# A change to a kernel

A Trainium2 kernel in raw Bass. Each change is traced through the code before it is run; then its result is given, and at the end why.

## The inputs

From the reference program:

~~~python
kernel_name = 'mk_recurrent_d1_jaxref_r4_8a5df0'
~~~

The reference program's inputs, by name, type and shape:

~~~text
L0_attn_hidden_states: float32 [8, 512, 512]
L0_attn_Wqkv_w: float32 [4096, 512]
L0_attn_Wqkv_b: float32 [4096]
L0_attn_lambda_q1: float32 [128]
L0_attn_lambda_k1: float32 [128]
L0_attn_lambda_q2: float32 [128]
L0_attn_lambda_k2: float32 [128]
L0_attn_subln_w: float32 [256]
L0_attn_out_w: float32 [512, 2048]
L0_attn_out_b: float32 [512]
L0_ffn_weight: float32 [512, 512]
L0_ffn_bias: float32 [512]
~~~

## The kernel

This version passes the check below. Parts that the changes do not touch are left out, as marked.

~~~python
import math
from contextlib import ExitStack
import concourse.bass as bass
from concourse import mybir
F32 = mybir.dt.float32
F16 = mybir.dt.float16
BF16 = mybir.dt.bfloat16
I32 = mybir.dt.int32
ALU = mybir.AluOpType
ACT = mybir.ActivationFunctionType
AX = mybir.AxisListType
MAX_REDUCE = bass.bass_isa.ReduceOp.max
P = 128
B, S, HID = 8, 512, 512
NT = S // P
NC = HID // P
G = 4
CH = 4096
D = 128
E = 2 * D
QC, KC, VC = 0, 16, 24
OC = 16
STEPS = 8
NS = G * STEPS
# ... lines 25 to 30 stand in the diff
SQ_SCALE = 2.0 ** -4 / ON_SCALE
MASKED = -2.0 ** 126
ROUND = (22 << 23) + (1 << 22)
QUANT = 6
QLINKS = 5
PREP = 2 + QUANT
# ... lines 37 to 39 left out
def schedule(has_prev, has_next):
    steps = [[] for _ in range(NS)]
    for g in (1, 2, 3):
        for s in range(STEPS):
            kind, j = PROJ[s]
            steps[(g - 1) * STEPS + s].append((kind, g, j))
    for k in range(NT):
        if has_prev:
            steps[2 * k + 1].append(("out", 0, k))
# ... lines 49 to 54 stand in the diff
        steps[last + 1] += [("xT", 0, 2), ("xT", 0, 3)]
        at = [2, 2, 3, 4, 5, 6, 6, 7]
        for s, (kind, j) in zip(at, PROJ):
            steps[last + s].append((kind, 0, j))
    else:
        for k in range(NT - 1):
            steps[3 * STEPS + 2 * k + 3].append(("last", 0, k))
    return steps
# ... lines 63 to 74 stand in the diff
        looped = not isinstance(b, int)
        keep = eng.snap if looped else (lambda v: v)
        self.step0 = keep(b * NS)
# ... lines 78 to 83 left out
        self.blk0 = keep(b * NT)
        self.steps = schedule(has_prev, has_next)
        self.order = [t for s in self.steps for t in s]
        self.first = [sum(map(len, self.steps[:s])) for s in range(NS)]
    def fill(self, kind, g, j):
        if kind in ("q", "k", "v") and g == 0 and self is not None:
            return self.fill0 + (PROJ.index((kind, j)) - len(PROJ))
        return self.fill0 + self.order.index((kind, g, j))
def build(nc, x_d, wqkv_d, bqkv_d, lq1_d, lk1_d, lq2_d, lk2_d, sub_d, ow_d, ob_d, fw_d, fb_d, out_d):
    x_v = x_d.rearrange("b (k p) h -> b p k h", p=P)
    out_v = out_d.rearrange("b (k p) h -> b p k h", p=P)
    ctx = ExitStack()
    with ctx:
        def sb(name, shape, dt):
            return ctx.enter_context(nc.sbuf_tensor(name, shape, dt))
        def sem(name):
            return ctx.enter_context(nc.semaphore(name))
        wqkv = sb("wqkv", [P, 2, NC, CH], F16)
        wout = sb("wout", [P, 2, OC, HID], F16)
        wffn = sb("wffn", [P, NC, HID], BF16)
        xT = sb("xT", [P, 2, NC, S], F16)
        heads = sb("heads", [P, 8192], F32)
        qkv = sb("qkv", [P, 8192], F32)
# ... lines 107 to 111 left out
        xin = sb("xin", [P, NT, HID], F32)
        aq = sb("aq", [P, NT, HID], BF16)
        aqT = sb("aqT", [P, NC, P], BF16)
        gate = sb("gate", [P, NT, HID], F32)
        t1 = sb("t1", [P, HID], F32)
        t2 = sb("t2", [P, HID], F32)
        pp = sb("pp", [P, 2, S], F32)
# ... lines 119 to 125 left out
        ident = sb("ident", [P, P], F32)
        identb = sb("identb", [P, P], BF16)
        mask = sb("mask", [P, P], F32)
        vbias = sb("vbias", [P, G, E], F32)
        obias = sb("obias", [P, HID], F32)
        fbias = sb("fbias", [P, HID], F32)
        bnat = t1[0:34, 0:P]
        bT = sb("bT", [P, 34], F32)
        amax = sb("amax", [P, G, 8], F32)
        babs = sb("babs", [P, G, 8], F32)
        bgrp = sb("bgrp", [P, G, 8], F32)
        bound = sb("bound", [P, G, 8], F32)
        scl = sb("scl", [P, G, 8], F32)
        bsc = sb("bsc", [P, G, 8], F32)
        ssc = sb("ssc", [P, 16], F32)
        small = sb("small", [P, 64], F32)
        neglam, sigma, cout = small[:, 0:1], small[:, 1:2], small[:, 2:3]
        eg = small[:, 4:8]
        subs = small[:, 8:10]
# ... lines 145 to 150 stand in the diff
        negmax = sb("negmax", [P, 2], F32)
        ebias = sb("ebias", [P, 2], F32)
        psum_l = sb("psum_l", [P, 2, 2], F32)
# ... lines 154 to 160 left out
        ps = ctx.enter_context(nc.psum_tensor("ps", [P, 8, 512], F32))
# ... lines 162 to 167 left out
        ld_lam = sem("ld_lam")
        ld_bias = sem("ld_bias")
        ld_w = [sem(f"ld_w{n}") for n in range(16)]
        ld_ow = [sem(f"ld_ow{n}") for n in range(8)]
        ld_fw = sem("ld_fw")
        ld_x = sem("ld_x")
        ld_res = sem("ld_res")
# ... lines 175 to 180 stand in the diff
        su_exp = sem("su_exp")
        su_bT = sem("su_bT")
        su_pe = sem("su_pe")
        su_hi = sem("su_hi")
        su_free = sem("su_free")
# ... lines 186 to 207 left out
        fill_done = sem("fill_done")
        fill_hi = sem("fill_hi")
        fill_free = sem("fill_free")
# ... lines 211 to 221 left out
        xn_done = sem("xn_done")
# ... lines 223 to 226 left out
        q_done = sem("q_done")
        block = ctx.enter_context(nc.Block())
        def wait(eng, s, value):
# ... lines 230 to 238 stand in the diff
        def chunk_of(kind, g, j):
            return {"q": QC + 4 * g, "k": KC + 2 * g, "v": VC + 2 * g}[kind] + j
        def scol(kind, g, j):
# ... lines 242 to 249 left out
        @block.sync
        def _(sp):
            sp.dma_start(bnat[0:32, :], bqkv_d.rearrange("(c p) -> c p", p=P)).then_inc(ld_small, 16)
# ... lines 253 to 264 stand in the diff
            sp.dma_start(fbias[:], fb_d.partition_broadcast(P)).then_inc(ld_bias, 16)
# ... lines 266 to 277 stand in the diff
                wait(sp, summed, blk0 + k + 1)
# ... lines 279 to 285 stand in the diff
                    for k in range(NT):
                        store(part.b - 1, k, part.blk0 - NT)
            batches(sp, body)
            for k in range(NT):
                store(B - 1, k, (B - 1) * NT)
            sp.wait_ge(res_free, 16 + 16 * B * NT)
        @block.tensor
        def _(pe):
            mm, tr = nc.tensor.matmul, nc.tensor.transpose
# ... lines 295 to 301 left out
            def fill(part, kind, g, j, n, parity):
                wait(pe, fill_free, n - 1)
                bank = fbank[parity]
# ... lines 305 to 309 left out
                elif kind == "v":
                    c = chunk_of(kind, g, 0)
                    ch = slice(c * P, (c + 2) * P)
                    for half in range(2):
                        tok = slice((2 * j + half) * P, (2 * j + half + 1) * P)
                        last = split3(bank[:, half * E:(half + 1) * E],
                                      [((xT[:, 0, a, tok], xT[:, 1, a, tok]), (wqkv[:, 0, a, ch], wqkv[:, 1, a, ch]))
                                       for a in range(NC)])
# ... lines 318 to 327 stand in the diff
                else:
                    tok = slice(j * P, (j + 1) * P)
                    last = split3(bank, [((oT[:, 0, c, tok], oT[:, 1, c, tok]), (wout[:, 0, c, :], wout[:, 1, c, :]))
                                         for c in range(OC)])
                last.then_inc(fill_done, 1)
# ... lines 333 to 352 left out
            def attend(g, s, step):
                i = s // 2
                wait(pe, pT_hi, step + 1)
                wait(pe, pT_lo, step + 1)
                wait(pe, on_done, step - 1)
                v = vv[g % 2]
# ... lines 359 to 400 stand in the diff
                for s in range(NS):
                    g, r = s // STEPS, s % STEPS
                    step = part.step0 + s
# ... lines 404 to 417 left out
                    for a, (kind, gg, j) in enumerate(part.steps[s]):
                        local = part.first[s] + a
                        if kind == "xT":
                            wait(pe, xn_done, part.blk0 + (NT + j + 1))
                        elif kind == "k" and gg == 0 and j == 0:
# ... lines 423 to 428 stand in the diff
                            wait(pe, oT_lo, part.pair0 + (G - 1) * NT + j + 1)
                        elif kind == "out":
                            wait(pe, oT_lo, part.pair0 - (NT - j - 1))
                        fill(part, kind, gg, j, part.fill0 + local, local % 2)
# ... lines 433 to 444 left out
            for k in range(NT - 1, NT):
                wait(pe, oT_lo, (B - 1) * (NS // 2) + (G - 1) * NT + k + 1)
                n = len(PROLOGUE) + FILLS_0 + (B - 2) * FILLS_B + len(sum(schedule(True, False), []))
                fill(None, "out", 0, k, n, n % 2)
        @block.scalar
        def _(act):
# ... lines 451 to 480 stand in the diff
                    act.wait_ge(fill_done, n + 1)
                    run(dst(kind, g, j, 0), bank, ACT.Identity, bias=bsc[:, g, scol(kind, g, j):scol(kind, g, j) + 1])\
                        .then_inc(fill_hi, 1)
                elif kind == "xT":
                    act.wait_ge(fill_done, n + 1)
                    run(xT[:, 0, :, j * P:(j + 1) * P], bank.rearrange("p (a n) -> p a n", a=NC),
                        ACT.Copy, scale=X_SCALE).then_inc(fill_hi, 1)
                elif kind == "v":
                    act.wait_ge(fill_free, n + 1)
                    run(vv[g % 2][:, 0, 2 * j:2 * j + 2, :], v32[:], ACT.Copy).then_inc(v_hi, 1)
                elif kind == "ffn":
                    act.wait_ge(fill_free, n + 1)
                    run(t2[:], t1[:], ACT.Tanh, scale=0.5).then_inc(tanh_done, 1)
            def exps(g, s, step):
# ... lines 495 to 497 left out
                for m, done in ((1, exp2_done), (0, exp_done)):
                    c = 4 * g + 2 * (s % 2) + m
                    run(pp[:, m, 0:w], sc_ps[:, m, 0:w], ACT.Exp, bias=ebias[:, m:m + 1],
                        scale=ssc[:, c:c + 1], accum_out=psum_l[:, s % 2, m:m + 1]).then_inc(done, 1)
            def normalised(s, step):
                wait(act, norm_done, step + 1)
                run(on[:, s % 2, :], o_ps[s % 2], ACT.Copy, scale=norm[:, 2:3]).then_inc(on_done, 1)
            def heads_hi(g, i, pair):
# ... lines 506 to 513 stand in the diff
                for s in range(NS):
                    g, r = s // STEPS, s % STEPS
# ... lines 516 to 518 left out
                    run(pT[:, 0, 0:w], pT_ps[:, 0:w], ACT.Copy, scale=sigma).then_inc(pT_hi, 1)
# ... lines 520 to 535 left out
        def _(dve):
            ts, tt, stt = nc.vector.tensor_scalar, nc.vector.tensor_tensor, nc.vector.scalar_tensor_tensor
            links = [0]
            def link(ins):
                links[0] += 1
                ins.then_inc(su_link, 1)
                dve.wait_ge(su_link, links[0])
            def power_scale(out, value, power):
                link(ts(value, value, 2.0 ** -30, None, ALU.max))
                link(ts(value.bitcast(I32), value.bitcast(I32), EXP_MASK, None, ALU.bitwise_and))
                link(ts(out.bitcast(I32), value.bitcast(I32), -1.0, float((254 + power) << 23), ALU.mult, ALU.add))
            def quantise(op, src, out, n, base):
                def blk(v):
                    return v.rearrange("p (a n) -> p a n", n=32)
                def wide(v):
                    return v.unsqueeze(2).broadcast_to([P, 16, 32])
                bits = am[:].bitcast(I32)
                if op == 0:
                    ts(q1[:].bitcast(I32), src.bitcast(I32), EXP_MASK, None, ALU.bitwise_and).then_inc(q_link, 1)
                elif op == 1:
                    nc.vector.tensor_reduce(out=am[:, 0, :], in_=blk(src), axis=AX.X, op=ALU.max,
                                            apply_absolute_value=True).then_inc(q_link, 1)
                elif op == 2:
                    wait(dve, q_link, base + 2)
                    ts(bits[:, 1, :], bits[:, 0, :], EXP_MASK, None, ALU.bitwise_and).then_inc(q_link, 1)
                    wait(dve, q_link, base + 3)
                    ts(bits[:, 2, :], bits[:, 1, :], float(ROUND - (2 << 23)), None, ALU.add).then_inc(q_link, 1)
                elif op == 3:
                    wait(dve, q_link, base + 4)
                    stt(out=blk(q1[:].bitcast(I32)), in0=blk(q1[:].bitcast(I32)), scalar=float(ROUND),
                        in1=wide(bits[:, 2, :]), op0=ALU.add, op1=ALU.max).then_inc(step_done, 1)
                elif op == 4:
                    wait(dve, round_done, n + 1)
                    stt(out=blk(q2[:]), in0=wide(am[:, 1, :]), scalar=1.5, in1=blk(q2[:]), op0=ALU.mult,
                        op1=ALU.min).then_inc(q_link, 1)
                else:
                    wait(dve, q_link, base + 5)
                    stt(out=blk(out), in0=wide(am[:, 1, :]), scalar=-1.5, in1=blk(q2[:]), op0=ALU.mult,
                        op1=ALU.max).then_inc(q_done, 1)
            dve.wait_ge(su_bT, 1)
            link(nc.vector.tensor_copy(bT[:], ps[:, 7, 0:34]))
            for c0, c1, col in ((KC, 8, 0), (QC, 16, 2), (VC, 8, 6)):
                last = nc.vector.tensor_copy(bgrp[:, :, col:col + c1 // G],
# ... lines 579 to 592 stand in the diff
                link(tt(v6, v6, v7, ALU.max))
# ... lines 594 to 612 stand in the diff
                          pp[:, 0, (2 * m + 1) * D:(2 * m + 2) * D], ALU.mult)
# ... lines 614 to 682 stand in the diff
                        wait(dve, ld_x, loaded)
                    nc.vector.bn_stats(stats[:], xin[:, k, :]).then_inc(stat1, 1)
                elif op == 1:
                    wait(dve, stat1, n + 1)
                    nc.vector.memset(apart, 0.0)
                    nc.vector.bn_aggr(mv[:], stats[:]).then_inc(stat2, 1)
                else:
                    if op == 2:
                        wait(dve, xn_done, n + 1)
                        if k == 0:
                            wait(dve, res_free, 16 * (n - NT + 1))
                    quantise(op - 2, xin[:, k, :], aq[:, k, :], n + NT, base)
            def fill(kind, g, j, n, parity, nhi, nv, nout):
                bank = fbank[parity]
                if kind in ("q", "k"):
                    dve.wait_ge(fill_hi, nhi + 1)
                    c = scol(kind, g, j)
                    stt(out=dst(kind, g, j, 1), in0=bank, scalar=bsc[:, g, c:c + 1], in1=dst(kind, g, j, 0),
                        op0=ALU.add, op1=ALU.subtract).then_inc(fill_free, 1)
                elif kind == "xT":
                    dve.wait_ge(fill_hi, nhi + 1)
                    tok = slice(j * P, (j + 1) * P)
                    stt(out=xT[:, 1, :, tok], in0=bank.rearrange("p (a n) -> p a n", a=NC), scalar=X_SCALE,
                        in1=xT[:, 0, :, tok], op0=ALU.mult, op1=ALU.subtract).then_inc(fill_free, 1)
                elif kind == "v":
                    dve.wait_ge(fill_done, n + 1)
                    wait(dve, v_lo, nv)
                    tt(v32[:], bank.rearrange("p (a e) -> p a e", a=2),
                       vbias[:, g, :].unsqueeze(1).broadcast_to([P, 2, E]), ALU.add).then_inc(fill_free, 1)
# ... lines 712 to 717 stand in the diff
                    tt(t1[:], bank, fbias[:], ALU.add).then_inc(fill_free, 1)
                else:
                    dve.wait_ge(fill_done, n + 1)
                    wait(dve, res_free, nout)
                    stt(out=res[:], in0=bank, scalar=cout, in1=obias[:], op0=ALU.mult, op1=ALU.add)\
                        .then_inc(fill_free, 1)
# ... lines 724 to 740 left out
            def combine(s, step):
# ... lines 742 to 747 left out
                ts(coef[:, 1:2], l[:, 0:1], coef[:, 0:1], neglam, ALU.mult, ALU.mult).then_inc(coef_done, 1)
                wait(dve, coef_done, step + 1)
                stt(out=pp[:, 0, 0:w], in0=pp[:, 1, 0:w], scalar=coef[:, 1:2], in1=pp[:, 0, 0:w],
                    op0=ALU.mult, op1=ALU.add).then_inc(comb_done, 1)
            def heads_lo(g, i, pair):
                wait(dve, oT_hi, pair + 1)
# ... lines 754 to 767 stand in the diff
                looped = not isinstance(part.b, int)
# ... lines 769 to 774 stand in the diff
                gates = []
                for s in range(NS):
                    g, r = s // STEPS, s % STEPS
                    step = part.step0 + s
# ... lines 779 to 813 left out
        def _(pool):
            pt = nc.gpsimd.tensor_tensor
            for m in (ident, identb, mask):
                nc.gpsimd.memset(m[:], 0.0).then_inc(consts, 1)
            pool.wait_ge(consts, 3)
            for m in (ident, identb):
                nc.gpsimd.affine_select(out=m[:], in_=m[:], compare_op=ALU.not_equal, fill=1.0, base=0,
# ... lines 821 to 827 stand in the diff
                wait(pool, q_added, n + 1)
                pt(q2[:], q2[:], q1[:], ALU.subtract).then_inc(round_done, 1)
            def root(n):
                wait(pool, stat2, n + 1)
                pt(rstd[:, 0:1], mv[:, 1:2], eps, ALU.add).then_inc(veps, 1)
                wait(pool, veps, n + 1)
                pt(rstd[:, 1:2], rstd[:, 0:1], minushalf, ALU.pow).then_inc(rstd_done, 1)
            def normalise(k, n):
                pt(xin[:, k, :], xin[:, k, :], mv[:, 0:1].broadcast_to([P, HID]), ALU.subtract).then_inc(centred, 1)
# ... lines 837 to 859 stand in the diff
                pt(res[:], res[:], gate[:, k, :], ALU.mult).then_inc(gated, 1)
                wait(pool, gated, n + 1)
                wait(pool, ld_res, (n + 1) * 16)
                pt(res[:], res[:], xres[:], ALU.add).then_inc(summed, 1)
            def body(part):
                nv = 0
# ... lines 866 to 871 stand in the diff
                            root(part.blk0 + (NT + k))
                        elif at == 1:
                            normalise(k, part.blk0 + (NT + k))
                        elif at == 3:
# ... lines 876 to 901 left out
def kernel(**inputs):
# ... lines 903 to 908 left out
    for name in _INS:
        a = _np.ascontiguousarray(inputs[name])
        arrays[f"in_{name}"] = a
        args.append(nc.dram_tensor(f"in_{name}", a.shape, _mybir.dt.from_np(a.dtype), kind="ExternalInput").ap())
    args.append(nc.dram_tensor("out_x", (B, S, HID), F32, kind="ExternalOutput").ap())
# ... lines 914 to 916 left out
~~~

## The check

Each version is built for the chip and then run in the instruction-level simulator with its race detector on. The run must end, and the outputs must be finite and agree with the reference within bounds. A version can fail by a data race, a semaphore race, a deadlock, NaN or inf, wrong values, a read of memory that it has not written, or a refusal by the build. The simulator fills memory that was never written with NaN and refuses most reads of bytes that still belong to an earlier tile. The race detector takes semaphore waits and drains, with what follows from them, as order. Queue order serves between TensorE's matmuls and transposes, except in the row-tile case below; on another engine it does not order a compute instruction's write after an earlier compute instruction's read, whatever the distance. It also counts as data races, when nothing orders them, two engines on one PSUM bank and 32-partition quadrant, reads included; two matmuls from different row tiles of one tiling mode into one bank and quadrant; and two Pool instructions in which different Q7 cores both read or both write the same 16 partitions, the cores being counted from each operand's start partition. A wait on an engine's compute instruction covers its earlier compute instructions. Most reads of SBUF or PSUM bytes last written under another tensor's name are refused, padding included.

## Change 1, to the kernel above

~~~diff
--- before.py
+++ after.py
@@ -25,6 +25,7 @@
 LAYER = 1
 LAMBDA_INIT = 0.8 - 0.6 * math.exp(-0.3 * LAYER)
 EPS = 1e-5
+HID_ROOT = math.sqrt(HID) * 1.001
 EXP_MASK = 0x7F800000
 X_SCALE = 16.0
 ON_SCALE = 2.0 ** 11
@@ -49,6 +50,9 @@
         first = STEPS if has_next else 3 * STEPS
         steps[first + 2 * k].append(("aT", 0, k))
         steps[first + 2 * k + 1].append(("ffn", 0, k))
+    if not has_prev:
+        for k in range(NT):
+            steps[2 * k + 2].insert(0, ("wT", 0, k))
     if has_next:
         last = 3 * STEPS
         steps[last] += [("xT", 0, 0), ("xT", 0, 1)]
@@ -63,12 +67,27 @@
 def prep_share(s, slot):
     return [(k, op) for k in range(NT) for op in range(PREP)
             if PREP_AT[op] == (s - FIRST_PREP - PREP_STEPS * k, slot)]
+def weight_share(s, slot):
+    at = {(0, 0): (0, 1), (0, 1): (2,), (0, 2): (3,), (1, 2): (4, 5)}
+    return [(s // 2, op) for op in at.get((s % 2, slot), ())] if s < 2 * NT else []
 PROLOGUE = [("xT", 0, k) for k in range(NT)] + [(kind, 0, j) for kind, j in PROJ]
 FILLS_0 = sum(map(len, schedule(False, True)))
 FILLS_B = sum(map(len, schedule(True, True)))
 assert len(PROLOGUE) % 2 == 0 and FILLS_0 % 2 == 0 and FILLS_B % 2 == 0
 HI_B = sum(t[0] in ("q", "k", "xT") for s in schedule(True, True) for t in s)
 HI_PRO = sum(t[0] in ("q", "k", "xT") for t in PROLOGUE)
+WB = 2 * NC * G
+OB = OC * HID // 512
+SETUP_BANKS = 6
+def setup_order():
+    order = [("w", n) for n in range(8)] + [("fill", i) for i in range(NT)]
+    i = NT
+    for n in range(8, WB):
+        order.append(("w", n))
+        if n % 3 == 1:
+            order.append(("fill", i))
+            i += 1
+    return order + [("fill", m) for m in range(i, len(PROLOGUE))] + [("o", n) for n in range(OB)]
 class Part:
     def __init__(self, eng, b, has_prev=True, has_next=True):
         self.b, self.prev, self.next = b, has_prev, has_next
@@ -145,6 +164,8 @@
         minushalf = small[:, 10:11]
         eps = small[:, 11:12]
         apart = small[:, 40:41]
+        half = small[:, 41:42]
+        root_hid = small[:, 42:43]
         oamax = small[:, 12:20]
         lamv = small[:, 24:32]
         otmp = small[:, 32:40]
@@ -175,6 +196,8 @@
         res_free = sem("res_free")
         consts = sem("consts")
         su_link = sem("su_link")
+        su_pool = sem("su_pool")
+        su_sq = sem("su_sq")
         su_req = sem("su_req")
         su_red = sem("su_red")
         su_scale = sem("su_scale")
@@ -230,9 +253,12 @@
             if isinstance(value, int) and value <= 0:
                 return
             eng.wait_ge(s, value)
-        def slot(n):
-            base = heads if n < 8 else qkv
-            return base[:, (n % 8) * 1024:(n % 8 + 1) * 1024].rearrange("p (a n) -> p a n", a=2)
+        def slot(kind, n):
+            t = n if kind == "w" else n + 4
+            base = qkv if t < 8 else heads
+            return base[:, (t % 8) * 1024:(t % 8 + 1) * 1024].rearrange("p (a n) -> p a n", a=2)
+        def setup_bank(m):
+            return ps[:, 2 + m % SETUP_BANKS, :]
         def tile_chunk(n):
             g, kind = n // 4, n % 4
             return [KC + 2 * g, QC + 4 * g, QC + 4 * g + 2, VC + 2 * g][kind]
@@ -253,12 +279,13 @@
             sp.dma_start(bnat[32:34, :], sub_d.rearrange("(c p) -> c p", p=P)).then_inc(ld_small, 16)
             def load_w(n):
                 c = tile_chunk(n)
-                sp.dma_start(slot(n), wqkv_d[c * P:(c + 2) * P, :].rearrange("(a p) h -> p a h", p=P))\
+                sp.dma_start(slot("w", n), wqkv_d[c * P:(c + 2) * P, :].rearrange("(a p) h -> p a h", p=P))\
                   .then_inc(ld_w[n], 16)
+            sp.dma_start(xin[:], x_v[0]).then_inc(ld_x, 16)
+            for n, v in enumerate((lq1_d, lk1_d, lq2_d, lk2_d)):
+                sp.dma_start(pp[:, 0, n * D:(n + 1) * D], v.partition_broadcast(P)).then_inc(ld_lam, 16)
             for n in range(4):
                 load_w(n)
-            for n, v in enumerate((lq1_d, lk1_d, lq2_d, lk2_d)):
-                sp.dma_start(pp[:, 0, n * D:(n + 1) * D], v.partition_broadcast(P)).then_inc(ld_lam, 16)
             sp.dma_start(vbias[:].rearrange("p g e -> p (g e)"),
                          bqkv_d[VC * P:CH].partition_broadcast(P)).then_inc(ld_bias, 16)
             sp.dma_start(obias[:], ob_d.partition_broadcast(P)).then_inc(ld_bias, 16)
@@ -266,12 +293,11 @@
             for n in range(4, 16):
                 load_w(n)
             sp.dma_start(gate[:], fw_d.rearrange("(k p) h -> p k h", p=P)).then_inc(ld_fw, 16)
-            sp.dma_start(xin[:], x_v[0]).then_inc(ld_x, 16)
             for n in range(8):
-                sp.wait_ge(su_req, n // 4 + 2)
-                sp.wait_ge(su_pe, 2 * (n + 1))
+                sp.wait_ge(su_sq, n // 4 + 2)
+                sp.wait_ge(su_pe, 2 * (n + 5))
                 nb, half = n // 2, n % 2
-                sp.dma_start(slot(n), ow_d[nb * P:(nb + 1) * P, half * 1024:(half + 1) * 1024]
+                sp.dma_start(slot("o", n), ow_d[nb * P:(nb + 1) * P, half * 1024:(half + 1) * 1024]
                              .rearrange("p (a n) -> p a n", a=2)).then_inc(ld_ow[n], 16)
             def store(part, k, blk0):
                 sp.dma_start(xres[:], x_v[part, :, k, :]).then_inc(ld_res, 16)
@@ -279,7 +305,7 @@
                 sp.dma_start(out_v[part, :, k, :], res[:]).then_inc(res_free, 16)
             def body(part):
                 wait(sp, fill_done, part.fill0 - len(PROJ))
-                wait(sp, q_done, part.blk0 + (NT + NT))
+                wait(sp, q_done, part.blk0 + (NT + NT) if part.prev else NT)
                 if part.next:
                     sp.dma_start(xin[:], x_v[part.b + 1]).then_inc(ld_x, 16)
                 if part.prev:
@@ -318,10 +344,10 @@
                 elif kind == "xT":
                     for a in range(NC):
                         last = tr(bank[:, a * P:(a + 1) * P], xin[:, j, a * P:(a + 1) * P], ident[:])
-                elif kind == "aT":
-                    half = bank.bitcast(BF16)
+                elif kind in ("aT", "wT"):
+                    src = aq[:, j, :] if kind == "aT" else gate[:, j, :].bitcast(BF16)
                     for a in range(NC):
-                        last = tr(half[:, a * P:(a + 1) * P], aq[:, j, a * P:(a + 1) * P], identb[:])
+                        last = tr(bank.bitcast(BF16)[:, a * P:(a + 1) * P], src[:, a * P:(a + 1) * P], identb[:])
                 elif kind == "ffn":
                     for a in range(NC):
                         last = mm(bank, aqT[:, a, :], wffn[:, a, :], start=a == 0, stop=a == NC - 1)
@@ -359,42 +385,26 @@
                 split3(o_ps[s % 2], [((pT[:, 0, k * P:(k + 1) * P], pT[:, 1, k * P:(k + 1) * P]),
                                       (v[:, 0, k, :], v[:, 1, k, :])) for k in range(i + 1)])\
                     .then_inc(pv_done, 1)
-            pe.wait_ge(consts, 6)
+            pe.wait_ge(consts, 10)
             pe.wait_ge(ld_small, 32)
             tr(ps[:, 7, 0:34], bnat, ident[0:34, 0:34]).then_inc(su_bT, 1)
             pe.wait_ge(su_link, 1)
-            n = 0
-            for t in range(16):
-                pe.wait_ge(ld_w[t], 16)
-                for a in range(2):
-                    wait(pe, su_free, n - 7)
-                    for c in range(NC):
-                        last = tr(ps[:, n % 8, c * P:(c + 1) * P], slot(t)[:, a, c * P:(c + 1) * P], ident[:])
-                    last.then_inc(su_pe, 1)
-                    n += 1
-            for k in range(NT):
-                pe.wait_ge(q_done, k + 1)
-                wait(pe, su_free, n - 7)
-                half = ps[:, n % 8, :].bitcast(BF16)
-                for c in range(NC):
-                    last = tr(half[:, c * P:(c + 1) * P], aq[:, k, c * P:(c + 1) * P], identb[:])
+            for kind, n in setup_order():
+                if kind == "fill":
+                    if n < NT:
+                        pe.wait_ge(xn_done, n + 1)
+                    elif n == NT:
+                        pe.wait_ge(fill_free, NT)
+                        pe.wait_ge(su_free, 8)
+                    fill(None, *PROLOGUE[n], n, n % 2)
+                    continue
+                m = n + (WB if kind == "o" else 0)
+                pe.wait_ge((ld_w if kind == "w" else ld_ow)[n // 2], 16)
+                wait(pe, su_free, m - (SETUP_BANKS - 1))
+                for c in range(4):
+                    last = tr(setup_bank(m)[:, c * P:(c + 1) * P], slot(kind, n // 2)[:, n % 2, c * P:(c + 1) * P], ident[:])
                 last.then_inc(su_pe, 1)
-                n += 1
-            for t in range(8):
-                pe.wait_ge(ld_ow[t], 16)
-                for a in range(2):
-                    wait(pe, su_free, n - 7)
-                    for c in range(4):
-                        last = tr(ps[:, n % 8, c * P:(c + 1) * P], slot(t)[:, a, c * P:(c + 1) * P], ident[:])
-                    last.then_inc(su_pe, 1)
-                    n += 1
-            pe.wait_ge(su_free, n)
-            for n, (kind, g, j) in enumerate(PROLOGUE):
-                if kind == "xT":
-                    pe.wait_ge(xn_done, j + 1)
-                elif n == NT:
-                    pe.wait_ge(fill_free, NT)
-                fill(None, kind, g, j, n, n % 2)
+            pe.wait_ge(su_free, WB + OB)
             pe.wait_ge(fill_free, len(PROLOGUE) - 4)
             scores(0, 0, 0)
             def body(part):
@@ -423,6 +433,8 @@
                             wait(pe, fill_free, part.fill0 + (part.order.index(("xT", 0, NT - 1)) + 1))
                         elif kind == "aT":
                             wait(pe, q_done, part.blk0 + (NT + j + 1))
+                        elif kind == "wT":
+                            wait(pe, q_done, NT + j + 1)
                         elif kind == "ffn":
                             wait(pe, fill_free, part.fill("aT", 0, j) + 1)
                         elif kind == "last":
@@ -451,30 +463,38 @@
             run = nc.scalar.activation
             act.wait_ge(su_req, 1)
             run(lamv[:, 2:4], lamv[:, 0:2], ACT.Exp).then_inc(su_exp, 1)
-            n = 0
-            hi = 0
-            for t in range(16):
-                g, kind = t // 4, t % 4
-                act.wait_ge(su_scale, g + 1)
-                for a in range(2):
-                    act.wait_ge(su_pe, n + 1)
-                    c = tile_chunk(t) + a
-                    run(wqkv[:, 0, :, c * P:(c + 1) * P], ps[:, n % 8, :].rearrange("p (a n) -> p a n", a=NC),
-                        ACT.Copy, scale=scl[:, g, 2 * kind + a:2 * kind + a + 1]).then_inc(su_hi, 1)
-                    n += 1
-            n += NT
-            act.wait_ge(su_scale, G + 1)
-            for t in range(8):
-                nb, half = t // 2, t % 2
-                for a in range(2):
-                    act.wait_ge(su_pe, n + 1)
-                    v = ps[:, n % 8, :].rearrange("p (c e n) -> p e c n", c=2, e=2)
-                    c0 = half * 8 + a * 4
-                    w = wout[:, 0, c0:c0 + 4, nb * P:(nb + 1) * P].rearrange("p (c e) n -> p e c n", e=2)
-                    for e in range(2):
-                        last = run(w[:, e], v[:, e], ACT.Copy, scale=subs[:, e:e + 1])
-                    last.then_inc(su_hi, 1)
-                    n += 1
+            def squares(g):
+                for t in range(4 * g, 4 * g + 4):
+                    act.wait_ge(ld_w[t], 16)
+                    for a in range(2):
+                        c = tile_chunk(t) + a
+                        last = run(wqkv[:, 0, :, c * P:(c + 1) * P], slot("w", t)[:, a, :].rearrange("p (a n) -> p a n", a=NC),
+                                   ACT.Square, accum_out=amax[:, g, 2 * (t % 4) + a:2 * (t % 4) + a + 1])
+                last.then_inc(su_sq, 1)
+            def w_high(n):
+                t, a = n // 2, n % 2
+                act.wait_ge(su_scale, t // 4 + 1)
+                act.wait_ge(su_pe, n + 1)
+                c, col = tile_chunk(t) + a, 2 * (t % 4) + a
+                run(wqkv[:, 0, :, c * P:(c + 1) * P], setup_bank(n).rearrange("p (a n) -> p a n", a=NC),
+                    ACT.Copy, scale=scl[:, t // 4, col:col + 1]).then_inc(su_hi, 1)
+            def o_squares():
+                for t in range(8):
+                    act.wait_ge(ld_ow[t], 16)
+                    nb, c0 = t // 2, t % 2 * 8
+                    last = run(wout[:, 0, c0:c0 + 8, nb * P:(nb + 1) * P],
+                               slot("o", t).rearrange("p a (c n) -> p (a c) n", n=P), ACT.Square,
+                               accum_out=oamax[:, t:t + 1])
+                last.then_inc(su_sq, 1)
+            def o_high(n):
+                act.wait_ge(su_scale, G + 1)
+                act.wait_ge(su_pe, WB + n + 1)
+                nb, c0 = n // 4, n % 4 * 4
+                v = setup_bank(WB + n).rearrange("p (c e n) -> p e c n", c=2, e=2)
+                w = wout[:, 0, c0:c0 + 4, nb * P:(nb + 1) * P].rearrange("p (c e) n -> p e c n", e=2)
+                for e in range(2):
+                    last = run(w[:, e], v[:, e], ACT.Copy, scale=subs[:, e:e + 1])
+                last.then_inc(su_hi, 1)
             def fill(part, kind, g, j, n, parity, nhi, nv, blk):
                 bank = fbank[parity]
                 if kind in ("q", "k"):
@@ -506,8 +526,16 @@
                 wait(act, oT_done, pair + 1)
                 run(oT[:, 0, 4 * g:4 * g + 4, i * P:(i + 1) * P], oT_ps.rearrange("p (c n) -> p c n", c=4), ACT.Copy)\
                     .then_inc(oT_hi, 1)
-            for n, (kind, g, j) in enumerate(PROLOGUE):
-                fill(None, kind, g, j, n, n % 2, 0, 0, 0)
+            squares(0)
+            for kind, n in setup_order():
+                if kind == "fill":
+                    fill(None, *PROLOGUE[n], n, n % 2, 0, 0, 0)
+                elif kind == "w":
+                    if n % 8 == 0:
+                        squares(n // 8 + 1) if n < WB - 8 else o_squares()
+                    w_high(n)
+                else:
+                    o_high(n)
             exps(0, 0, 0)
             def body(part):
                 pair0 = part.step0 // 2 if isinstance(part.step0, int) else act.snap(part.b * (NS // 2))
@@ -579,14 +607,6 @@
                                              bT[:, c0:c0 + c1].rearrange("p (g c) -> p g c", g=G))
             link(last)
             link(stt(out=babs[:], in0=bgrp[:], scalar=-1.0, in1=bgrp[:], op0=ALU.mult, op1=ALU.max))
-            def scan(g):
-                for t in range(4 * g, 4 * g + 4):
-                    dve.wait_ge(ld_w[t], 16)
-                    last = nc.vector.tensor_reduce(out=amax[:, g, 2 * (t % 4):2 * (t % 4) + 2], in_=slot(t),
-                                                   axis=AX.X, op=ALU.max, apply_absolute_value=True)
-                link(last)
-                stt(out=bound[:, g, :], in0=amax[:, g, :], scalar=float(HID), in1=babs[:, g, :],
-                    op0=ALU.mult, op1=ALU.add).then_inc(su_req, 1)
             def scales(g):
                 dve.wait_ge(su_red, g + 1)
                 v6, v7 = amax[:, g, 6:7], amax[:, g, 7:8]
@@ -594,19 +614,45 @@
                 link(nc.vector.tensor_copy(v7, v6))
                 power_scale(scl[:, g, :], amax[:, g, :], 10)
                 ts(bsc[:, g, :], bgrp[:, g, :], X_SCALE, None, ALU.mult)
+                s4 = ssc[:, 4 * g:4 * g + 4]
                 for m in range(4):
-                    last = tt(ssc[:, 4 * g + m:4 * g + m + 1], scl[:, g, 2 + m:3 + m],
-                              scl[:, g, m % 2:m % 2 + 1], ALU.mult)
-                link(last)
+                    tt(s4[:, m:m + 1], scl[:, g, 2 + m:3 + m], scl[:, g, m % 2:m % 2 + 1], ALU.mult)
+                ts(vbias[:, g, :], vbias[:, g, :], scl[:, g, 6:7], X_SCALE, ALU.mult, ALU.mult)
+                link(ts(eg[:, g:g + 1], scl[:, g, 6:7], sigma, None, ALU.mult))
                 tt(bsc[:, g, :], bsc[:, g, :], scl[:, g, :], ALU.mult).then_inc(su_scale, 1)
-            def low(t, n):
-                g, kind = t // 4, t % 4
-                for a in range(2):
-                    dve.wait_ge(su_hi, n + a + 1)
-                    c = tile_chunk(t) + a
-                    stt(out=wqkv[:, 1, :, c * P:(c + 1) * P], in0=ps[:, (n + a) % 8, :].rearrange("p (a n) -> p a n", a=NC),
-                        scalar=scl[:, g, 2 * kind + a:2 * kind + a + 1], in1=wqkv[:, 0, :, c * P:(c + 1) * P],
-                        op0=ALU.mult, op1=ALU.subtract).then_inc(su_free, 1)
+                nc.vector.reciprocal(s4, s4)
+                link(tt(eg[:, g:g + 1], eg[:, g:g + 1], eg[:, g:g + 1], ALU.mult))
+                ts(eg[:, g:g + 1], eg[:, g:g + 1], EPS * (X_SCALE / ON_SCALE) ** 2, None, ALU.mult)
+                link(ts(s4, s4, float(D) ** -0.5 / X_SCALE ** 2, None, ALU.mult))
+            def w_low(n):
+                t, a = n // 2, n % 2
+                dve.wait_ge(su_hi, n + 1)
+                c, col = tile_chunk(t) + a, 2 * (t % 4) + a
+                stt(out=wqkv[:, 1, :, c * P:(c + 1) * P], in0=setup_bank(n).rearrange("p (a n) -> p a n", a=NC),
+                    scalar=scl[:, t // 4, col:col + 1], in1=wqkv[:, 0, :, c * P:(c + 1) * P],
+                    op0=ALU.mult, op1=ALU.subtract).then_inc(su_free, 1)
+            def o_scales():
+                dve.wait_ge(su_sq, G + 1)
+                nc.vector.tensor_reduce(out=otmp[:, 1:2], in_=bT[:, 32:34], axis=AX.X, op=ALU.max,
+                                        apply_absolute_value=True)
+                nc.vector.tensor_reduce(out=otmp[:, 0:1], in_=oamax[:, 0:8], axis=AX.X, op=ALU.max).then_inc(su_req, 1)
+                dve.wait_ge(su_red, G + 1)
+                link(tt(otmp[:, 4:5], otmp[:, 2:3], otmp[:, 3:4], ALU.mult))
+                power_scale(otmp[:, 5:6], otmp[:, 4:5], 14)
+                ts(subs, bT[:, 32:34], otmp[:, 5:6], 1.0 - LAMBDA_INIT, ALU.mult, ALU.mult).then_inc(su_scale, 1)
+                link(nc.vector.reciprocal(otmp[:, 6:7], otmp[:, 5:6]))
+                ts(obias[:], obias[:], 0.5, None, ALU.mult)
+                link(ts(cout, otmp[:, 6:7], 0.5 / ON_SCALE, None, ALU.mult))
+            def o_low(n):
+                dve.wait_ge(su_hi, WB + n + 1)
+                nb, c0 = n // 4, n % 4 * 4
+                v = setup_bank(WB + n).rearrange("p (c e n) -> p e c n", c=2, e=2)
+                w = [wout[:, part, c0:c0 + 4, nb * P:(nb + 1) * P].rearrange("p (c e) n -> p e c n", e=2)
+                     for part in range(2)]
+                for e in range(2):
+                    last = stt(out=w[1][:, e], in0=v[:, e], scalar=subs[:, e:e + 1], in1=w[0][:, e],
+                               op0=ALU.mult, op1=ALU.subtract)
+                last.then_inc(su_free, 1)
             dve.wait_ge(ld_lam, 64)
             for m in range(2):
                 last = tt(pp[:, 1, m * D:(m + 1) * D], pp[:, 0, 2 * m * D:(2 * m + 1) * D],
@@ -614,69 +660,14 @@
             link(last)
             nc.vector.tensor_reduce(out=lamv[:, 0:2], in_=pp[:, 1, 0:2 * D].rearrange("p (m d) -> p m d", m=2),
                                     axis=AX.X, op=ALU.add).then_inc(su_req, 1)
-            scan(0)
-            for g in range(G):
-                scales(g)
-                if g + 1 < G:
-                    scan(g + 1)
-                for t in range(4 * g, 4 * g + 4):
-                    low(t, 2 * t)
-            dve.wait_ge(ld_fw, 16)
-            dve.wait_ge(res_free, 16)
-            for k in range(NT):
-                for op in range(QUANT):
-                    quantise(op, gate[:, k, :], aq[:, k, :], k, k * QLINKS)
-            for k in range(NT):
-                n = 32 + k
-                dve.wait_ge(su_pe, n + 1)
-                nc.vector.tensor_copy(wffn[:, :, k * P:(k + 1) * P],
-                                      ps[:, n % 8, :].bitcast(BF16)[:, 0:512].rearrange("p (a n) -> p a n", a=NC))\
-                    .then_inc(su_free, 1)
-            for t in range(8):
-                dve.wait_ge(ld_ow[t], 16)
-                last = nc.vector.tensor_reduce(out=oamax[:, t:t + 1], in_=slot(t), axis=AX.XY, op=ALU.max,
-                                               apply_absolute_value=True)
-            link(last)
-            nc.vector.tensor_reduce(out=otmp[:, 1:2], in_=bT[:, 32:34], axis=AX.X, op=ALU.max, apply_absolute_value=True)
-            nc.vector.tensor_reduce(out=otmp[:, 0:1], in_=oamax[:, 0:8], axis=AX.X, op=ALU.max).then_inc(su_req, 1)
-            dve.wait_ge(su_red, G + 1)
-            link(tt(otmp[:, 4:5], otmp[:, 2:3], otmp[:, 3:4], ALU.mult))
-            power_scale(otmp[:, 5:6], otmp[:, 4:5], 14)
-            link(nc.vector.reciprocal(otmp[:, 6:7], otmp[:, 5:6]))
-            ts(cout, otmp[:, 6:7], 0.5 / ON_SCALE, None, ALU.mult)
-            ts(subs, bT[:, 32:34], otmp[:, 5:6], 1.0 - LAMBDA_INIT, ALU.mult, ALU.mult).then_inc(su_scale, 1)
-            dve.wait_ge(su_exp, 1)
-            link(tt(lamv[:, 4:5], lamv[:, 2:3], lamv[:, 3:4], ALU.subtract))
-            link(ts(lamv[:, 5:6], lamv[:, 4:5], LAMBDA_INIT, None, ALU.add))
-            link(ts(neglam, lamv[:, 5:6], -1.0, None, ALU.mult))
-            link(tt(lamv[:, 6:7], lamv[:, 5:6], neglam, ALU.max))
-            link(ts(lamv[:, 7:8], lamv[:, 6:7], float(S), 1.0, ALU.mult, ALU.add))
-            power_scale(sigma, lamv[:, 7:8], 14)
-            link(ts(eg, scl[:, :, 6], sigma, None, ALU.mult))
-            link(tt(eg, eg, eg, ALU.mult))
-            link(ts(eg, eg, EPS * (X_SCALE / ON_SCALE) ** 2, None, ALU.mult))
-            link(nc.vector.reciprocal(ssc[:], ssc[:]))
-            link(ts(ssc[:], ssc[:], float(D) ** -0.5 / X_SCALE ** 2, None, ALU.mult))
-            dve.wait_ge(ld_bias, 48)
-            ts(obias[:], obias[:], 0.5, None, ALU.mult)
-            for g in range(G):
-                last = ts(vbias[:, g, :], vbias[:, g, :], scl[:, g, 6:7], X_SCALE, ALU.mult, ALU.mult)
-            link(last)
-            nc.vector.memset(eps, EPS)
-            link(nc.vector.memset(minushalf, -0.5))
-            for t in range(8):
-                nb, half = t // 2, t % 2
-                for a in range(2):
-                    n = 36 + 2 * t + a
-                    dve.wait_ge(su_hi, n - NT + 1)
-                    v = ps[:, n % 8, :].rearrange("p (c e n) -> p e c n", c=2, e=2)
-                    c0 = half * 8 + a * 4
-                    w = [wout[:, part, c0:c0 + 4, nb * P:(nb + 1) * P].rearrange("p (c e) n -> p e c n", e=2)
-                         for part in range(2)]
-                    for e in range(2):
-                        last = stt(out=w[1][:, e], in0=v[:, e], scalar=subs[:, e:e + 1], in1=w[0][:, e],
-                                   op0=ALU.mult, op1=ALU.subtract)
-                    last.then_inc(su_free, 1)
+            def lambdas():
+                dve.wait_ge(su_exp, 1)
+                link(tt(lamv[:, 4:5], lamv[:, 2:3], lamv[:, 3:4], ALU.subtract))
+                link(ts(lamv[:, 5:6], lamv[:, 4:5], LAMBDA_INIT, None, ALU.add))
+                link(ts(neglam, lamv[:, 5:6], -1.0, None, ALU.mult))
+                link(tt(lamv[:, 6:7], lamv[:, 5:6], neglam, ALU.max))
+                link(ts(lamv[:, 7:8], lamv[:, 6:7], float(S), 1.0, ALU.mult, ALU.add))
+                power_scale(sigma, lamv[:, 7:8], 14)
             def prepare(k, op, n, loaded, base):
                 if op == 0:
                     if k == 0:
@@ -712,6 +703,11 @@
                 elif kind == "aT":
                     dve.wait_ge(fill_done, n + 1)
                     nc.vector.tensor_copy(aqT[:].rearrange("p a n -> p (a n)"), bank.bitcast(BF16)[:, 0:HID])\
+                        .then_inc(fill_free, 1)
+                elif kind == "wT":
+                    dve.wait_ge(fill_done, n + 1)
+                    nc.vector.tensor_copy(wffn[:, :, j * P:(j + 1) * P],
+                                          bank.bitcast(BF16)[:, 0:HID].rearrange("p (a n) -> p a n", a=NC))\
                         .then_inc(fill_free, 1)
                 elif kind == "ffn":
                     dve.wait_ge(fill_done, n + 1)
@@ -754,14 +750,32 @@
                 tok = slice(i * P, (i + 1) * P)
                 tt(oT[:, 1, 4 * g:4 * g + 4, tok], oT_ps.rearrange("p (c n) -> p c n", c=4),
                    oT[:, 0, 4 * g:4 * g + 4, tok], ALU.subtract).then_inc(oT_lo, 1)
-            dve.wait_ge(su_pe, 36)
             for k in range(NT):
-                for op in range(PREP):
-                    prepare(k, op, k, 16, (NT + k) * QLINKS)
+                wait(dve, xn_done, k)
+                for op in range(2):
+                    prepare(k, op, k, 16, 0)
+                if k == 0:
+                    lambdas()
+            dve.wait_ge(ld_bias, 48)
+            dve.wait_ge(res_free, 16)
             nhi = 0
-            for n, (kind, g, j) in enumerate(PROLOGUE):
-                fill(kind, g, j, n, n % 2, nhi, j, 0)
-                nhi += kind != "v"
+            for kind, n in setup_order():
+                if kind == "fill":
+                    kind, g, j = PROLOGUE[n]
+                    fill(kind, g, j, n, n % 2, nhi, j, 0)
+                    nhi += kind != "v"
+                elif kind == "w":
+                    if n % 8 == 0:
+                        scales(n // 8)
+                    w_low(n)
+                    k, at = divmod(n - 8, 6)
+                    if at in (0, 4) and 0 <= k < NT:
+                        for op in range(2, PREP - 2) if at == 0 else range(PREP - 2, PREP):
+                            prepare(k, op, k, 16, k * QLINKS)
+                else:
+                    if n == 0:
+                        o_scales()
+                    o_low(n)
             maxima(0, 0, 0)
             combine(0, 0)
             def body(part):
@@ -769,6 +783,10 @@
                 pair0 = dve.snap(part.b * (NS // 2)) if looped else part.b * (NS // 2)
                 quant0 = dve.snap(part.b * (QLINKS * NT) + 2 * QLINKS * NT) if looped else (part.b + 2) * QLINKS * NT
                 def prepare_some(s, slot):
+                    for k, op in weight_share(s, slot) if not part.prev else ():
+                        if (k, op) == (0, 0):
+                            dve.wait_ge(ld_fw, 16)
+                        quantise(op, gate[:, k, :], gate[:, k, :].bitcast(BF16)[:, 0:HID], NT + k, (NT + k) * QLINKS)
                     for k, op in prep_share(s, slot) if part.next else ():
                         prepare(k, op, part.blk0 + (NT + k), (part.b + 2) * 16, quant0 + QLINKS * k)
                 nhi = nv = 0
@@ -821,7 +839,10 @@
                                         pattern=[[-1, P]], channel_multiplier=1).then_inc(consts, 1)
             nc.gpsimd.affine_select(out=mask[:], in_=mask[:], compare_op=ALU.is_ge, fill=MASKED, base=0,
                                     pattern=[[-1, P]], channel_multiplier=1).then_inc(consts, 1)
+            for v, value in ((eps, EPS), (minushalf, -0.5), (half, 0.5), (root_hid, HID_ROOT)):
+                nc.gpsimd.memset(v, value).then_inc(consts, 1)
             nc.gpsimd.memset(res[:], 0.0).then_inc(res_free, 16)
+            pool.wait_ge(consts, 10)
             def round_off(src, n):
                 wait(pool, step_done, n + 1)
                 pt(q2[:], src, q1[:], ALU.add).then_inc(q_added, 1)
@@ -837,23 +858,37 @@
                 wait(pool, rstd_done, n + 1)
                 wait(pool, centred, n + 1)
                 pt(xin[:, k, :], xin[:, k, :], rstd[:, 1:2].broadcast_to([P, HID]), ALU.mult).then_inc(xn_done, 1)
-            for g in range(G):
-                pool.wait_ge(su_req, g + 2)
-                nc.gpsimd.partition_all_reduce(amax[:, g, :], bound[:, g, :], P, MAX_REDUCE).then_inc(su_red, 1)
+            links = [0]
+            def link(ins):
+                links[0] += 1
+                ins.then_inc(su_pool, 1)
+                pool.wait_ge(su_pool, links[0])
+            def bounds(g):
+                b = bound[:, g, :]
+                pool.wait_ge(su_sq, g + 1)
+                pool.wait_ge(su_req, 1)
+                link(pt(b, amax[:, g, :], half.broadcast_to([P, 8]), ALU.pow))
+                link(pt(b, b, root_hid.broadcast_to([P, 8]), ALU.mult))
+                link(pt(b, b, babs[:, g, :], ALU.add))
+                nc.gpsimd.partition_all_reduce(amax[:, g, :], b, P, MAX_REDUCE).then_inc(su_red, 1)
             for k in range(NT):
-                round_off(gate[:, k, :], k)
-            pool.wait_ge(su_req, G + 2)
-            nc.gpsimd.partition_all_reduce(otmp[:, 2:4], otmp[:, 0:2], P, MAX_REDUCE).then_inc(su_red, 1)
-            for k in range(NT):
+                if k == NT - 1:
+                    bounds(0)
                 root(k)
                 normalise(k, k)
-                round_off(xin[:, k, :], NT + k)
+            for g in range(1, G):
+                bounds(g)
+                round_off(xin[:, g - 1, :], g - 1)
+            round_off(xin[:, NT - 1, :], NT - 1)
             def v_low(g, j, nv):
                 pool.wait_ge(v_hi, nv + 1)
                 pt(vv[g % 2][:, 1, 2 * j:2 * j + 2, :], v32[:], vv[g % 2][:, 0, 2 * j:2 * j + 2, :],
                    ALU.subtract).then_inc(v_lo, 1)
             for j in range(2):
                 v_low(0, j, j)
+            pool.wait_ge(su_req, 2)
+            link(pt(otmp[:, 0:1], otmp[:, 0:1], half, ALU.pow))
+            nc.gpsimd.partition_all_reduce(otmp[:, 2:4], otmp[:, 0:2], P, MAX_REDUCE).then_inc(su_red, 1)
             def finish(k, n, free):
                 wait(pool, fill_free, free)
                 wait(pool, gate_done, n + 1)
@@ -866,6 +901,8 @@
                 for s in range(NS):
                     g, r = s // STEPS, s % STEPS
                     step = part.step0 + s
+                    if not part.prev and s % 2 == 1 and s < 2 * NT:
+                        round_off(gate[:, s // 2, :], NT + s // 2)
                     k, at = divmod(s - FIRST_PREP, PREP_STEPS)
                     if part.next and 0 <= k < NT:
                         if at == 0:
~~~

### Trace

1. Hunks in order.
 - Constants: `HID_ROOT`. `schedule`: four `wT` fills in the first part. `weight_share`, `WB`=32, `OB`=16, `SETUP_BANKS`=6, `setup_order`.
 - `half` and `root_hid` in `small` columns 41 and 42. New semaphores `su_pool`, `su_sq`.
 - `slot(kind, n)` remapped over `qkv` and `heads`; `setup_bank` gives banks 2 to 7.
 - SP: x and lambda loads moved first; o loads wait on `su_sq` and `su_pe`; body wait on `q_done` changed.
 - PE: `wT` in `fill`; setup interleaved by `setup_order`.
 - ACT: `squares`, `w_high`, `o_squares`, `o_high`.
 - DVE: `scan` removed; `scales` enlarged; `w_low`, `o_scales`, `o_low`, `lambdas`; x quantised before gate; `wT` fill; gate quantised in the first part's body.
 - Pool: four memsets, `bounds`, new `round_off` order and indices.

2. `setup_order` by hand: w0..w7, fills 0..3, then w8..w31 with a fill after n = 10, 13, 16, 19, 22, 25, 28, 31. That is eight fills, reaching 12 = `len(PROLOGUE)`; the tail adds none, then o0..o15. PE, ACT and DVE all walk this list.

3. Slots. w tiles 0..7 lie in `qkv`, 8..15 in `heads`. o tile n takes t = n+4: `qkv` slots 4..7, then `heads` slots 0..3. Could a load overwrite a tile still being read? For o0, `su_pe` ≥ 10 covers units 8 and 9, which are tile 4; `su_sq` ≥ 2 covers the squares of tiles 4..7. For o7, `su_pe` ≥ 24 covers units 22 and 23 (tile 11), and `su_sq` ≥ 3 covers tiles 8..11. Both readers are covered. Whether the group 0 projections stay in `qkv` slots 0..3 depends on left-out views.

4. PSUM. Unit m reuses its bank after `wait(pe, su_free, m - (SETUP_BANKS - 1))`: unit 6 waits for 1, the release of unit 0. The bank of `bT` (7) is used again by unit 5, after `pe.wait_ge(su_link, 1)`. The definition of `fbank` is left out.

5. ACT scratch. `squares` writes `wqkv[:, 0]`, later rewritten by `w_high`. Is this write after write ordered? `su_sq` leads to Pool `bounds`, `su_red`, DVE `scales`, `su_scale`, and then `act.wait_ge(su_scale, t // 4 + 1)`. The chain closes it. `o_squares` has the same chain through `su_req` and `su_scale` 5.

6. `bounds`: pow of a sum of squares by 0.5, times the root of HID, plus `babs`. The operands are SBUF `[P, 8]`, with broadcasts from `half` and `root_hid`, written by Pool itself before `pool.wait_ge(consts, 10)` (3+3+4 = 10). `babs` was linked on DVE before `su_req` reached 1. Each step is linked on `su_pool`. Closed.

7. DVE `scales`: the products, `vbias` and first `eg` write precede a link, and that wait covers earlier DVE instructions. `sigma` comes from `lambdas`, linked, and `vbias` follows `ld_bias` 48. The last `s4` link covers `eg`. Closed.

8. DVE and Pool start. DVE runs ops 0 and 1 for k = 0..3, each after `wait(dve, xn_done, k)`. Pool does `root` and `normalise` for k = 0, 1, 2, then `bounds(0)`, then k = 3. `stat2` 1..4 is supplied each time and `xn_done` reaches 4. `bounds(0)` needs only `su_sq` 1 and `su_req` 1. `scales(0)` gets `su_red` 1, w0..w7 pass, and the xT fills pass on `xn_done`. No cycle so far.

9. Quantisation in the prologue. Pool now issues, after that loop:
 `for g in range(1, G): bounds(g); round_off(xin[:, g - 1, :], g - 1)`.
 So the first is `round_off(xin[:, 0, :], 0)`: it waits for `step_done` 1, and its last operation raises `round_done` to 1. The second, with n = 1, waits for `step_done` 2.

10. DVE at w8: `divmod(0, 6)` = (0, 0), so ops 2..5 of `prepare(0, op, 0, 16, 0)` run. These are quantise ops 0..3 with base 0; op 2 waits `q_link` 2, then 3; op 3 waits 4 and raises `step_done` to 1. Those link counts fit base 0. Pool proceeds: `round_done` = 1.

11. DVE at w12: `divmod(4, 6)` = (0, 4), so ops 6 and 7 run, which are quantise ops 4 and 5. Which n reaches quantise? `prepare` ends with
 `quantise(op - 2, xin[:, k, :], aq[:, k, :], n + NT, base)`.
 The diff leaves that line alone: one hunk ends at old line 682 and the next starts at 712, with 29 lines between on both sides. With n = 0 and NT = 4, quantise gets 4. Op 4 is `wait(dve, round_done, n + 1)`, that is `round_done` ≥ 5.

12. Is 5 reachable? In the version before the change, gate rounds took indices 0..3 and x rounds took `NT + k`, so n + NT was exact. Now the prologue x rounds come first, as indices 0..3, and gate takes `NT + k` in the first part's body. The printed increments of `round_done` are all in `round_off`, one each. Pool stands with `round_done` = 1; after `bounds(2)` its `round_off` 1 needs `step_done` 2. The second `step_done` comes from DVE quantise op 3 of k = 1, at w14, behind the blocked DVE wait at w12. DVE waits for Pool and Pool waits for DVE.

13. Could another path lift `round_done`? Later Pool work (`round_off` 2 and 3, gate rounds) sits behind the same blocked queue. `wait` skips only integers ≤ 0, and 5 is not skipped. The Trainium skill's debugging page names an unsatisfiable set of semaphore waits as a usual cause of a hang. ACT and PE then stall too: with w13 never released by DVE, PE cannot go past a few more units.

14. Remaining places, briefly. SP's body wait parses as `(blk0 + 2*NT) if prev else NT`, which fits four x quantisations. `wT` waits for `q_done` NT + j + 1, which fits gate second. Gate's link base `(NT + k) * QLINKS` = 20..35 sits between the prologue's 0..15 and the body's 40. These follow the new order; the `n + NT` of the shared `prepare` keeps the old one.

15. Ranking. The circular wait is met at DVE w12 on every schedule, before any output is stored. The slot reuse and the squares scratch close on their waits, and no earlier race or illegal operand is shown in the printed lines. The forecast is a hang between DVE, on `round_done` 5, and Pool, on `step_done` 2.

Verdict before the run: it deadlocks (chance of passing: 4 in 100).

### Result

The version deadlocked.

~~~text
DeadlockException: Deadlock detected!
simulate(): machine quiescent with 51 timeline(s) still parked — deadlock:
  core 0 I-10021: parked on SemWait { wait: SyncWait { sync_type: semaphore, id: 181, ant_name: Some("step_done"), wait_mode: sem_ge_imm, wait_value: Some(2), wait_reg: None }, receive_overhead_ns: 35 }
  core 0 I-372: parked on SemWait { wait: SyncWait { sync_type: semaphore, id: 142, ant_name: Some("su_free"), wait_mode: sem_ge_imm, wait_value: Some(14), wait_reg: None }, receive_overhead_ns: 29 }
~~~

## Trying a fix

Steps 9 to 12 found it. The parked wait `step_done` 2 is Pool's `round_off` 1, behind DVE's wait for `round_done` 5. PE's `su_free` 14 is unit 19, since DVE released 13 units. The prologue needs index n; the bodies still need `n + NT`.

~~~diff
--- before.py
+++ after.py
@@ -669,5 +669,5 @@
                 link(ts(lamv[:, 7:8], lamv[:, 6:7], float(S), 1.0, ALU.mult, ALU.add))
                 power_scale(sigma, lamv[:, 7:8], 14)
-            def prepare(k, op, n, loaded, base):
+            def prepare(k, op, n, loaded, base, ahead=NT):
                 if op == 0:
                     if k == 0:
@@ -683,5 +683,5 @@
                         if k == 0:
                             wait(dve, res_free, 16 * (n - NT + 1))
-                    quantise(op - 2, xin[:, k, :], aq[:, k, :], n + NT, base)
+                    quantise(op - 2, xin[:, k, :], aq[:, k, :], n + ahead, base)
             def fill(kind, g, j, n, parity, nhi, nv, nout):
                 bank = fbank[parity]
@@ -772,5 +772,5 @@
                     if at in (0, 4) and 0 <= k < NT:
                         for op in range(2, PREP - 2) if at == 0 else range(PREP - 2, PREP):
-                            prepare(k, op, k, 16, k * QLINKS)
+                            prepare(k, op, k, 16, k * QLINKS, 0)
                 else:
                     if n == 0:
~~~

Prologue quantisations now wait for `round_done` 1 to 4, which Pool supplies in that order; gate keeps 5 to 8 and the bodies continue from 9. The link bases already fit. What the deadlock may have hidden is the position of the v projections, where `v_lo` could form another cycle, and aliases of the scratch tiles in left-out lines. The printed counts close, so a pass is likelier than not. Chance of passing: 77 in 100.

The patched version passed the check.

The pass bears out the miscount and shows that no second fault was hidden from the simulator; the patched version was not run on a chip. The patch cures the fault: `ahead` is 0 only in the later setup call, and the waits keep their overlap and order. The setup call for ops 0 and 1 never reaches `quantise`, so its default is harmless. The worries stated before this run, about the v projections and scratch aliases, rested on left-out lines.

## Why change 1 failed

The rule is in the code: a wait on a counting semaphore ends only if enough increments can come without passing through that wait. `round_done` rises once per `round_off`, in Pool's order. In the original kernel the gate rounds took indices 0 to 3 first, which kept `n + NT` exact in the setup. The Trainium skill's page on debugging hangs names unsatisfiable semaphore waits as a cause, so a chip would hang too (not run).

The trace in hindsight. The forecast was right. Steps 11 and 12 decided it and hold. Step 13's remark that PE stops a few units later also fits the message. Steps 3 and 4 rested partly on left-out lines, the group 0 views and `fbank`; the pass of the patched version settles those two for the simulator, and it says nothing of the chip. The trace named no second fault, and the run showed none.

To carry over. When a change reorders work that shares a counting semaphore, recompute the index at each wait, including those inside unchanged helpers such as `prepare`, against the new order of increments.
